# A change to a kernel

A Trainium2 kernel in Tile. Each change is traced through the code before it is run; then its result is given, and at the end why.

## The inputs

From the reference program:

~~~python
kernel_name = 'mk_adj_resnorm_d2_adj_128_4f014b'
~~~

The reference program's inputs, by name, type and shape:

~~~text
x: float32 [16, 1024, 128]
adj: float32 [16, 1024, 1024]
nodemask: float32 [16, 1024]
L0_gnn_weight: float32 [4, 128, 128]
L0_gnn_w_ih: float32 [4, 384, 128]
L0_gnn_w_hh: float32 [4, 384, 128]
L0_gnn_b_ih: float32 [4, 384]
L0_gnn_b_hh: float32 [4, 384]
L1_gnn_Wr1: float32 [128, 128]
L1_gnn_Wx1: float32 [128, 128]
L1_gnn_b1: float32 [128]
L1_gnn_g1: float32 [128]
L1_gnn_be1: float32 [128]
L1_gnn_Wr2: float32 [128, 128]
L1_gnn_Wx2: float32 [128, 128]
L1_gnn_b2: float32 [128]
L1_gnn_g2: float32 [128]
L1_gnn_be2: float32 [128]
L1_gnn_Wr3: float32 [128, 128]
L1_gnn_Wx3: float32 [128, 128]
L1_gnn_b3: float32 [128]
L1_gnn_g3: float32 [128]
L1_gnn_be3: float32 [128]
L1_gnn_Wl: float32 [384, 128]
L1_gnn_bl: float32 [128]
~~~

## The kernel

This version passes the check below. Parts that the changes do not touch are left out, as marked.

~~~python
from contextlib import ExitStack
import concourse.bass as bass
import concourse.tile as tile
from concourse import mybir
from concourse.masks import make_identity
from concourse._compat import with_exitstack
# ... lines 7 to 12 stand in the diff
ALU = mybir.AluOpType
AX = mybir.AxisListType
PSUM = bass.MemoryType.PSUM
DRAM = bass.MemoryType.DRAM
P = 128
B = 16
N = 1024
C = 128
NB = N // P
HF = 512
L0 = 4
ROW = 141
TAIL = 135
RKW = 144
MAGIC = 8388608.0
HALVES = 4194304.0
def rows_of(ap):
    return ap.rearrange("(k p) c -> p k c", p=P)
def bcast_row(ap_row, n):
    return bass.AP(tensor=ap_row.tensor, offset=ap_row.offset, ap=[[0, P], [1, n]])
class Dilate:
    def __init__(self, ctx, tc, cst, adj, not_r):
        self.tc, self.nc, self.cst, self.adj, self.not_r = tc, tc.nc, cst, adj, not_r
        nc = self.nc
        pool = lambda name, **k: ctx.enter_context(tc.tile_pool(name=name, **k))
        self.one = pool("d_one", bufs=1)
        self.two = pool("d_two", bufs=2)
        self.small = pool("d_small", bufs=3)
        self.dram = pool("d_dram", bufs=1, space=DRAM)
        self.ps = pool("d_ps", bufs=1, space=PSUM)
        self.removed = [self.dram.tile([N, N], BF, name=f"rt{b}") for b in range(B)]
        self.coef = self.one.tile([B, ROW], F32, name="coef")
        nc.vector.memset(self.coef, 1.0)
        nc.vector.memset(self.coef[:, TAIL + 1:TAIL + 2], -1.0)
        nc.vector.memset(self.coef[:, TAIL + 2:TAIL + 3], -0.5)
        nc.vector.memset(self.coef[:, TAIL + 5:TAIL + 6], 2.0)
        self.stage = self.one.tile([P, B, ROW], BF, name="stage")
        for i, v in ((1, -8.5), (2, 1.0), (3, MAGIC), (4, -MAGIC), (5, 0.0)):
            nc.vector.memset(self.stage[:, :, TAIL + i:TAIL + i + 1], v)
        self.counts = self.one.tile([P, B, NB], F32, name="counts")
        self.free = {}
    def load(self, k, b):
        nc, n0 = self.nc, k * P
        a = self.two.tile([P, N], F32, name="d_a")
        nc.sync.dma_start(a, self.adj[b, n0:n0 + P, :])
        ns = self.one.tile([P, N], U8, name=f"ns{b}")
        self.free[b] = ns
        nc.gpsimd.tensor_scalar(ns[:, n0:], a[:, n0:], 0.0, None, op0=ALU.is_le)
        if k:
            rt = self.two.tile([P, N], BF, name="d_rt")
            nc.sync.dma_start(rt[:, :n0], self.removed[b][n0:n0 + P, :n0])
            nc.vector.scalar_tensor_tensor(ns[:, :n0], a[:, :n0], 0.0, rt[:, :n0],
                                           op0=ALU.is_le, op1=ALU.max)
        nc.vector.tensor_reduce(self.counts[:, b, :], ns.rearrange("p (k j) -> p k j", k=NB),
                                axis=AX.X, op=ALU.add)
        nc.gpsimd.tensor_scalar(self.stage[:, b, k:k + P], ns[:, n0:n0 + P], -1.0, 1.0,
                                op0=ALU.mult, op1=ALU.add)
    def start_chain(self, k):
        nc, st = self.nc, self.stage
        if k:
            nc.vector.tensor_scalar(st[:, :, :k], self.counts[:, :, :k], -1.0, float(P),
                                    op0=ALU.mult, op1=ALU.add)
        if k + 1 < NB:
            nc.vector.tensor_scalar(st[:, :, k + P:TAIL], self.counts[:, :, k + 1:], -1.0, float(P),
                                    op0=ALU.mult, op1=ALU.add)
        nc.vector.tensor_copy(st[:, :, TAIL:TAIL + 1],
                              self.cst["first"][:, k, :].rearrange("p (b o) -> p b o", o=1))
        self.S = self.one.tile([B, P, ROW], BF, name="chain")
        for b in range(B):
            nc.sync.dma_start(self.S[b:b + 1], st[:, b, :])
        self.par = self.two.tile([B, P, 4], F32, name="par")
    def chain_step(self, k, t):
        nc, S = self.nc, self.S
        rk = self.small.tile([B, RKW], F32, name="d_rank")
        nc.vector.tensor_tensor_scan(rk[:, :ROW], self.coef, S[:, t, :], 0.0,
                                     op0=ALU.mult, op1=ALU.add)
# ... lines 89 to 96 left out
        lo, hi = k + t + 1, k + P
        x = self.small.tile([B, P], F32, name="d_x")
        y = self.small.tile([B, P], F32, name="d_y")
        r = self.small.tile([B, P], BF, name="d_r")
        nc.vector.tensor_scalar(x[:, :m], rk[:, lo:hi], q[:, 2:3], q[:, 0:1],
                                op0=ALU.subtract, op1=ALU.mult)
        nc.vector.scalar_tensor_tensor(y[:, :m], rk[:, lo:hi], q[:, 3:4], x[:, :m],
                                       op0=ALU.subtract, op1=ALU.mult)
        nc.vector.scalar_tensor_tensor(r[:, :m], y[:, :m], q[:, 1:2], S[:, t, lo:hi],
                                       op0=ALU.is_equal, op1=ALU.mult)
        col = S[:, t + 1:, k + t]
        nc.vector.scalar_tensor_tensor(col, r[:, :m], 0.0, col, op0=ALU.is_equal, op1=ALU.mult)
    def end_chain(self, k):
        nc = self.nc
        pt = self.ps.tile([P, 4, B], F32, name="d_tr")
        for i in range(4):
            nc.tensor.transpose(pt[:, i, :], self.par[:, :, i], self.cst["ident"][:B, :B])
        self.row = self.two.tile([P, 6, B], F32, name="d_row")
        row = self.row
        nc.vector.tensor_copy(row[:, :4, :], pt)
        nc.vector.scalar_tensor_tensor(row[:, 4, :], row[:, 2, :], -1.0, row[:, 0, :],
                                       op0=ALU.mult, op1=ALU.mult)
        nc.vector.tensor_scalar(row[:, 5, :], row[:, 3, :], -1.0, None, op0=ALU.mult)
        self.back = self.one.tile([P, B, P], BF, name="d_back")
        for b in range(B):
            nc.sync.dma_start(self.back[:, b, :], self.S[b:b + 1, :, k:k + P])
    def rank(self, k, b):
        nc, n0, row, ns = self.nc, k * P, self.row, self.free[b]
        nc.gpsimd.tensor_scalar(ns[:, n0:n0 + P], self.back[:, b, :], -1.0, 1.0,
                                op0=ALU.mult, op1=ALU.add)
        rk = self.two.tile([P, N], F32, name="d_rk")
        nc.vector.tensor_tensor_scan(rk, self.cst["one_col"].to_broadcast([P, N]), ns, 0.0,
                                     op0=ALU.add, op1=ALU.subtract)
        x = self.two.tile([P, N], BF, name="d_x1")
        y = self.two.tile([P, N], BF, name="d_x2")
        nc.scalar.activation(x, rk, AF.Identity, bias=row[:, 4, b:b + 1], scale=row[:, 0, b:b + 1])
        nc.scalar.activation(y, rk, AF.Identity, bias=row[:, 5, b:b + 1])
        nc.gpsimd.tensor_tensor(x, x, y, ALU.mult)
        return x
    def remove(self, k, b, x):
        nc, n0, row, ns = self.nc, k * P, self.row, self.free[b]
        nr = self.two.tile([P, N], BF, name="d_nr")
        nc.vector.scalar_tensor_tensor(nr, x, row[:, 1, b:b + 1], ns, op0=ALU.not_equal, op1=ALU.max)
        nc.sync.dma_start(self.not_r[b][n0:n0 + P, :], nr)
        later = NB - 1 - k
        if later:
            pt = self.ps.tile([P, NB - 1, P], BF, name="d_tr")
            for i in range(later):
                c0 = n0 + (i + 1) * P
                nc.tensor.transpose(pt[:, i, :], nr[:, c0:c0 + P], self.cst["ident_b"])
            rt = self.two.tile([P, NB - 1, P], BF, name="d_rt2")
            nc.scalar.activation(rt[:, :later, :], pt[:, :later, :], AF.Copy, bias=1.0, scale=-1.0)
            nc.sync.dma_start(rows_of(self.removed[b][n0 + P:, n0:n0 + P]), rt[:, :later, :])
    def steps(self):
        for b in range(B):
            self.load(0, b)
            yield 3.0
        for k in range(NB):
            self.start_chain(k)
            for t in range(P):
                self.chain_step(k, t)
                yield 1.9
            self.end_chain(k)
            x = {}
            for i in range(B + 3):
                if i < B:
                    x[i] = self.rank(k, i)
                if 1 <= i <= B:
                    self.remove(k, i - 1, x.pop(i - 1))
                if i >= 3 and k + 1 < NB:
                    self.load(k + 1, i - 3)
                yield 5.0
class Gru:
    def __init__(self, ctx, tc, cst, x, adj, weight, w_ih, w_hh, b_ih, b_hh, summed):
        self.tc, self.nc, self.cst = tc, tc.nc, cst
        self.x, self.adj, self.summed = x, adj, summed
        nc = self.nc
        pool = lambda name, **k: ctx.enter_context(tc.tile_pool(name=name, **k))
        self.one = pool("g_one", bufs=1)
        self.adjp = pool("g_adj", bufs=10)
        self.wk = pool("g_wk", bufs=2)
        self.ps1 = pool("g_ps1", bufs=1, space=PSUM)
        self.ps2 = pool("g_ps2", bufs=2, space=PSUM)
        self.ps3 = pool("g_ps3", bufs=3, space=PSUM)
        self.w = self.one.tile([C, L0, C], F32, name="gw")
        nc.sync.dma_start(self.w, weight.rearrange("l c d -> c l d"))
        self.wi = self.one.tile([C, L0, 3, C], F32, name="gwi")
        self.wh = self.one.tile([C, L0, 3, C], F32, name="gwh")
        for src, dst in ((w_ih, self.wi), (w_hh, self.wh)):
            for l in range(L0):
                t = self.wk.tile([C, 3, C], F32, name="g_w_in")
                nc.sync.dma_start(t, src[l].rearrange("(g p) c -> p g c", p=C))
                pt = self.ps2.tile([P, 4, P], F32, name="g_hw")
                for g in range(3):
                    nc.tensor.transpose(pt[:, g, :], t[:, g, :], cst["ident"])
                nc.vector.tensor_copy(dst[:, l], pt[:, :3, :])
        self.bi = self.one.tile([C, L0 * 3], F32, name="gbi")
        self.bh = self.one.tile([C, L0 * 3], F32, name="gbh")
        for src, dst in ((b_ih, self.bi), (b_hh, self.bh)):
            t = self.wk.tile([L0 * 3, C], F32, name="g_b_in")
            nc.sync.dma_start(t, src.rearrange("l (g c) -> (l g) c", c=C))
            pt = self.ps2.tile([P, 4, P], F32, name="g_hw")
            nc.tensor.transpose(pt[:, 0, :L0 * 3], t, cst["ident"][:L0 * 3, :L0 * 3])
            nc.vector.tensor_copy(dst, pt[:, 0, :L0 * 3])
        self.bs = self.one.tile([C, L0 * 3], F32, name="gbs")
        nc.vector.tensor_add(self.bs, self.bi, self.bh)
    def load_x(self, b):
        xr = self.one.tile([P, NB, C], F32, name="g_x")
        self.nc.sync.dma_start(xr, rows_of(self.x[b]))
        return xr
    def load_adj(self, b, j):
        a = self.adjp.tile([P, N], F32, name="g_a")
        self.nc.sync.dma_start(a, self.adj[b, j * P:(j + 1) * P, :])
        return a
    def steps(self):
        nc, cst = self.nc, self.cst
        nxt = [self.load_adj(0, j) for j in range(NB)]
        for b in range(B):
            xr, adj = self.load_x(b), nxt
            nxt = []
            h = []
            for f in range(2):
                pt = self.ps2.tile([P, 4, P], F32, name="g_hw")
                for i in range(4):
                    nc.tensor.transpose(pt[:, i, :], xr[:, 4 * f + i, :], cst["ident"])
                ht = self.wk.tile([C, HF], F32, name="g_h", bufs=5)
# ... lines 223 to 225 left out
            for l in range(L0):
                hw = []
                for f in range(2):
                    pt = self.ps2.tile([P, 4, C], F32, name="g_hw")
# ... lines 230 to 232 left out
                    ht = self.wk.tile([P, 4, C], F32, name="g_hws", bufs=3)
# ... lines 234 to 236 left out
                new = []
                for f in range(2):
                    cols = slice(f * HF, (f + 1) * HF)
                    pm = self.ps1.tile([C, HF], F32, name="g_m")
                    last = l == L0 - 1 and f == 1 and b + 1 < B
# ... lines 242 to 249 left out
                    gate = []
                    for g in range(2):
                        pg = self.ps3.tile([C, HF], F32, name="g_g")
# ... lines 253 to 258 left out
                    ph = self.ps3.tile([C, HF], F32, name="g_g")
                    nc.tensor.matmul(ph, self.wh[:, l, 2, :], h[f], start=True, stop=True)
                    px = self.ps3.tile([C, HF], F32, name="g_g")
# ... lines 262 to 273 left out
            for f in range(2):
                pt = self.ps2.tile([P, 4, P], F32, name="g_hw")
                for i in range(4):
                    nc.tensor.transpose(pt[:, i, :], h[f][:, i * P:(i + 1) * P], cst["ident"])
                for i in range(4):
                    k = 4 * f + i
                    nc.vector.scalar_tensor_tensor(xr[:, k, :], pt[:, i, :], cst["mask"][:, k, b:b + 1],
                                                   xr[:, k, :], op0=ALU.mult, op1=ALU.add)
            nc.sync.dma_start(rows_of(self.summed[b]), xr)
            yield 3.0
def interleave(streams):
    live = [[g, total, 0.0] for g, total in streams]
    while live:
        s = min(live, key=lambda s: s[2] / s[1])
        try:
            s[2] += next(s[0])
        except StopIteration:
            live.remove(s)
class Norm:
    def __init__(self, nc, pool, eps):
        self.nc, self.pool, self.eps = nc, pool, eps
# ... lines 295 to 308 left out
def sage_layers(ctx, tc, cst, adj, mask, not_r, summed, x1, W, vec, Wl, bl, out):
    nc = tc.nc
    ident = cst["ident"]
    pool = lambda name, c=ctx, **k: c.enter_context(tc.tile_pool(name=name, **k))
    one = pool("s_one", bufs=1)
    keep = pool("s_keep", bufs=1)
    wk = pool("s_wk", bufs=2)
# ... lines 316 to 342 left out
    def transposed(src, n, evac):
        pt = ps2.tile([P, 4, P], F32, name="s_tr")
        for i in range(4):
            nc.tensor.transpose(pt[:, i, :], src(i), ident)
        dst = wk.tile([P, 4, P], F32, name=n, bufs=3)
        evac(dst, pt)
        return dst
    def sage(l, b, rows, ht, at, rd, mf, stats, psa, pso):
# ... lines 351 to 356 left out
        for f in range(2):
# ... lines 358 to 365 left out
            bias = vt[:, 3 * l:3 * l + 1]
# ... lines 367 to 401 left out
    with ExitStack() as c1:
# ... lines 403 to 405 left out
        pse = pool("a_pse", c1, bufs=2, space=PSUM)
        psa = pool("a_psa", c1, bufs=1, space=PSUM)
        pso = pool("a_pso", c1, bufs=2, space=PSUM)
        stats = one.tile([C, 2 * B, 6], F32, name="bn_st0")
        for b in range(B):
            s = ld.tile([P, NB, C], F32, name="a_s")
            nc.sync.dma_start(s, rows_of(summed[b]))
            nr = []
            for f in range(2):
                t = nrp.tile([P, 4, N], BF, name="a_nr")
                nc.sync.dma_start(t, rows_of(not_r[b][f * HF:(f + 1) * HF, :]))
                nr.append(t)
            norm(s, s)
            nc.sync.dma_start(rows_of(x1[b]), s)
            ht = [transposed(lambda i: s[:, 4 * f + i, :], "s_t4",
                             lambda d, p: nc.scalar.copy(d, p)).rearrange("p a b -> p (a b)")
                  for f in range(2)]
            rows = [s[:, 4 * f:4 * f + 4, :] for f in range(2)]
            at4 = [atp.tile([P, 4, N], F32, name="a_at") for _ in range(2)]
            at = [at4[j // 4][:, j % 4, :] for j in range(NB)]
            for k in range(NB):
                a = ld.tile([P, N], F32, name="a_a")
                nc.sync.dma_start(a, adj[b, k * P:(k + 1) * P, :])
                nc.vector.scalar_tensor_tensor(a, a, 0.0, nr[k // 4][:, k % 4, :], op0=ALU.max, op1=ALU.mult)
                for f in range(2):
                    pe = pse.tile([P, 4, P], F32, name="a_pe")
                    for i in range(4):
                        j = 4 * f + i
                        nc.tensor.transpose(pe[:, i, :], a[:, j * P:(j + 1) * P], ident)
                    nc.vector.tensor_mul(at4[f][:, :, k * P:(k + 1) * P], pe,
                                         nr[f][:, :, k * P:(k + 1) * P])
            rd = wk.tile([P, N], F32, name="s_rd", bufs=1)
            for f in range(2):
                pd = pso.tile([P, HF], F32, name="s_o")
                for j in range(NB):
                    nc.tensor.matmul(pd, ones, at[j][:, f * HF:(f + 1) * HF],
                                     start=(j == 0), stop=(j == NB - 1))
                nc.vector.tensor_scalar(rd[:, f * HF:(f + 1) * HF], pd, 1.0, None, op0=ALU.max)
            nc.vector.reciprocal(rd, rd)
            nc.sync.dma_start(rdeg[b], rd[0:1, :])
            for f in range(2):
                nc.sync.dma_start(adj_t[b][4 * f:4 * f + 4].rearrange("k p n -> p k n"), at4[f])
            mf = row_tile("s_mf", mask[b])
            sage(0, b, rows, ht, at, rd, mf, stats, psa, pso)
# ... lines 450 to 452 left out
    def project(l, b, ht, pp):
        for f in range(2):
            po = pp.tile([C, HF], F32, name="s_p")
            nc.tensor.matmul(po, wl[:, l, :], ht[f], start=True, stop=True)
            if l == 0:
                if f == 0:
                    acc[b] = [acc_pool.tile([C, HF], F32, name=f"acc{b}_{g}") for g in range(2)]
                nc.scalar.copy(acc[b][f], po)
            else:
                nc.vector.tensor_add(acc[b][f], po, acc[b][f])
    with ExitStack() as c2:
        atp = pool("b_at", c2, bufs=8)
        psa = pool("b_psa", c2, bufs=1, space=PSUM)
        pso = pool("b_pso", c2, bufs=2, space=PSUM)
        psp = pool("b_psp", c2, bufs=1, space=PSUM)
        for l in (1, 2):
            stats = one.tile([C, 2 * B, 6], F32, name=f"bn_st{l}")
            for b in range(B):
                at = []
                for j in range(NB):
                    t = atp.tile([P, N], F32, name="b_at")
                    nc.sync.dma_start(t, adj_t[b][j])
                    at.append(t)
                rd = row_tile("s_rd", rdeg[b])
                mf = row_tile("s_mf", mask[b])
                ht = normed(b)
                rows = [transposed(lambda i: ht[f][:, i * P:(i + 1) * P], "s_t4",
                                   lambda d, p: nc.vector.tensor_copy(d, p)) for f in range(2)]
                project(l - 1, b, ht, psp)
                sage(l, b, rows, ht, at, rd, mf, stats, psa, pso)
            affine = batch_norm(l, stats)
    with ExitStack() as c3:
        ld = pool("c_ld", c3, bufs=2)
        psp = pool("c_psp", c3, bufs=2, space=PSUM)
        for b in range(B):
            s = ld.tile([P, NB, C], F32, name="c_x")
            nc.sync.dma_start(s, rows_of(x1[b]))
            ht = normed(b)
            project(2, b, ht, psp)
            for f in range(2):
                pt = ps2.tile([P, 4, P], F32, name="s_tr")
                for i in range(4):
                    nc.tensor.transpose(pt[:, i, :], acc[b][f][:, i * P:(i + 1) * P], ident)
                for i in range(4):
                    k = 4 * f + i
                    m = cst["mask"][:, k, b:b + 1]
                    y = wk.tile([P, C], F32, name="c_y")
                    nc.vector.scalar_tensor_tensor(y, pt[:, i, :], m, blb, op0=ALU.mult, op1=ALU.add)
                    nc.vector.scalar_tensor_tensor(s[:, k, :], y, m, s[:, k, :],
                                                   op0=ALU.mult, op1=ALU.add)
            norm(s, s)
            nc.sync.dma_start(rows_of(out[b]), s)
def make_consts(tc, one, wk, ps, nodemask):
    nc = tc.nc
    ident = one.tile([P, P], F32, name="ident")
    make_identity(nc, ident)
    ident_b = one.tile([P, P], BF, name="ident_b")
    nc.vector.tensor_copy(ident_b, ident)
    one_col = one.tile([P, 1], BF, name="one_col")
    nc.vector.memset(one_col, 1.0)
    nm = wk.tile([B, N], F32, name="nm_in")
    nc.sync.dma_start(nm, nodemask)
    pm = ps.tile([P, NB, B], F32, name="nm_ps")
    for k in range(NB):
        nc.tensor.transpose(pm[:, k, :], nm[:, k * P:(k + 1) * P], ident[:B, :B])
    mask = one.tile([P, NB, B], F32, name="mask")
    nc.vector.tensor_copy(mask, pm)
    t = wk.tile([P, NB, B], F32, name="nm_t")
    nc.vector.tensor_scalar(t, mask, 0.0, 4106.0, op0=ALU.is_equal, op1=ALU.mult)
    first = one.tile([P, NB, B], BF, name="first")
    nc.vector.tensor_scalar(first, t, -10.0, None, op0=ALU.add)
    return {"ident": ident, "ident_b": ident_b, "one_col": one_col, "mask": mask, "first": first}
class FixPoint:
    G = 4
    ROUNDS = 2
    def __init__(self, ctx, tc, cst, adj, not_r):
        self.tc, self.nc, self.cst, self.adj, self.not_r = tc, tc.nc, cst, adj, not_r
# ... lines 530 to 536 stand in the diff
        nc.vector.memset(tri, 1.0)
        nc.gpsimd.affine_select(tri, tri, pattern=[[1, P]], compare_op=ALU.is_ge, fill=0.0,
# ... lines 539 to 690 stand in the diff
        not_r = [dram.tile([N, N], BF, name=f"nr{b}") for b in range(B)]
        summed = [dram.tile([N, C], F32, name=f"sum{b}") for b in range(B)]
        x1 = [dram.tile([N, C], F32, name=f"x1_{b}") for b in range(B)]
        with ExitStack() as c:
            gru = Gru(c, tc, cst, x, adj, weight, w_ih, w_hh, b_ih, b_hh, summed)
            dil = Dilate(c, tc, cst, adj, not_r)
            c.enter_context(tc.manual_schedule(engines={mybir.EngineType.DVE}))
            interleave([(dil.steps(), 16 * 3.0 + NB * (P * 1.9 + (B + 3) * 5.0)),
                        (gru.steps(), B * (6.0 + L0 * 26.0))])
        sage_layers(ctx, tc, cst, adj, nodemask, not_r, summed, x1, W, vec, Wl, bl, out)
@with_exitstack
def kernel_body(ctx: ExitStack, tc: tile.TileContext, x, adj, nodemask,
                            weight, w_ih, w_hh, b_ih, b_hh, W, vec, Wl, bl, out):
    nc = tc.nc
    one = ctx.enter_context(tc.tile_pool(name="consts", bufs=1))
    with tc.tile_pool(name="c_wk", bufs=1) as wk, tc.tile_pool(name="c_ps", bufs=1, space=PSUM) as ps:
        cst = make_consts(tc, one, wk, ps, nodemask)
    with ExitStack() as ctx:
        dram = ctx.enter_context(tc.tile_pool(name="e_dram", bufs=1, space=DRAM))
        not_r = dram.tile([B, N, N], BF, name="e_nr")
# ... lines 711 to 720 stand in the diff
    again = nc.values_load(bad[0:1, 0:1], min_val=0, max_val=1,
                           skip_runtime_bounds_check_because="0 or 1 by is_gt")
    with tc.If(again > 0):
        general(tc, cst, x, adj, nodemask, weight, w_ih, w_hh, b_ih, b_hh, W, vec, Wl, bl, out)
_INS = (["x", "adj", "nodemask"]
        + [f"L0_gnn_{n}" for n in ("weight", "w_ih", "w_hh", "b_ih", "b_hh")]
        + [f"L1_gnn_{n}{i}" for i in (1, 2, 3) for n in ("Wr", "Wx", "b", "g", "be")]
        + ["L1_gnn_Wl", "L1_gnn_bl"])
def kernel(**inputs):
    import numpy as _np
    import concourse.bacc as _bacc
    from concourse.bass_utils import run_bass_kernel_spmd as _run
    nc = _bacc.Bacc("TRN2", target_bir_lowering=False, num_devices=1)
    arrays, ap = {}, {}
    for name in _INS:
        a = _np.ascontiguousarray(inputs[name])
        arrays[f"in_{name}_dram"] = a
        ap[name] = nc.dram_tensor(f"in_{name}_dram", a.shape, mybir.dt.from_np(a.dtype),
                                  kind="ExternalInput").ap()
    out = nc.dram_tensor("out_0_dram", (B, N, C), F32, kind="ExternalOutput").ap()
    with tile.TileContext(nc) as tc:
        kernel_body(
            tc, ap["x"], ap["adj"], ap["nodemask"],
            *[ap[f"L0_gnn_{n}"] for n in ("weight", "w_ih", "w_hh", "b_ih", "b_hh")],
            W=[ap[f"L1_gnn_{n}{i}"] for i in (1, 2, 3) for n in ("Wr", "Wx")],
            vec=[ap[f"L1_gnn_{n}{i}"] for i in (1, 2, 3) for n in ("b", "g", "be")],
            Wl=ap["L1_gnn_Wl"], bl=ap["L1_gnn_bl"], out=out)
    r = _run(nc, [arrays], core_ids=[0])
    return r.results[0]["out_0_dram"]
~~~

## The check

Each version is built for the chip and then run in the instruction-level simulator with its race detector on. The run must end, and the outputs must be finite and agree with the reference within bounds. A version can fail by a data race, a semaphore race, a deadlock, NaN or inf, wrong values, a read of memory that it has not written, or a refusal by the build. The simulator fills memory that was never written with NaN and refuses most reads of bytes that still belong to an earlier tile. Tile gives a tile its slot at its first write; tiles of one tag take their slots in the order in which the code first writes them, while other ready work may be reordered; a deadlock over slots is found when the kernel is built. The race detector takes semaphore waits and drains, with what follows from them, as order. Queue order serves between TensorE's matmuls and transposes, except in the row-tile case below; on another engine it does not order a compute instruction's write after an earlier compute instruction's read, whatever the distance. It also counts as data races, when nothing orders them, two engines on one PSUM bank and 32-partition quadrant, reads included; two matmuls from different row tiles of one tiling mode into one bank and quadrant; and two Pool instructions in which different Q7 cores both read or both write the same 16 partitions, the cores being counted from each operand's start partition. A wait on an engine's compute instruction covers its earlier compute instructions. Most reads of SBUF or PSUM bytes last written under another tensor's name are refused, padding included.

## Change 1, to the kernel above

~~~diff
--- before.py
+++ after.py
@@ -7,6 +7,7 @@
 F32 = mybir.dt.float32
 BF = mybir.dt.bfloat16
 F16 = mybir.dt.float16
+FR = mybir.dt.float32r
 I32 = mybir.dt.int32
 U8 = mybir.dt.uint8
 AF = mybir.ActivationFunctionType
@@ -530,7 +531,8 @@
         nc, G = self.nc, self.G
         pool = lambda name, **k: ctx.enter_context(tc.tile_pool(name=name, **k))
         self.one = pool("f_one", bufs=1)
-        self.two = pool("f_two", bufs=2)
+        self.rows = pool("f_rows", bufs=6)
+        self.wide = pool("f_wide", bufs=3)
         self.small = pool("f_small", bufs=2)
         self.ps = pool("f_ps", bufs=1, space=PSUM)
         tri = self.one.tile([P, P], F32, name="f_tri32")
@@ -539,152 +541,300 @@
                                 base=0, channel_multiplier=-1)
         self.tri = self.one.tile([P, P], BF, name="f_tri")
         nc.vector.tensor_copy(self.tri, tri)
-        self.none = self.one.tile([P, NB, B], F32, name="f_none")
-        nc.vector.tensor_scalar(self.none, cst["mask"], 0.0, None, op0=ALU.is_equal)
+        self.first = self.one.tile([P, NB, B], F32, name="f_first")
+        nc.vector.tensor_scalar(self.first, cst["mask"], 0.0, -8192.0, op0=ALU.is_equal, op1=ALU.mult)
         self.zero = self.one.tile([P, 1], F32, name="f_zero")
         nc.vector.memset(self.zero, 0.0)
+        self.const = self.one.tile([P, 3, G], F32, name="f_const")
+        for i, v in enumerate((0.0, 1.0, HALVES)):
+            nc.vector.memset(self.const[:, i, :], v)
         n = B // G * NB
-        self.bad = self.one.tile([P, 2, n], F32, name="f_bad")
+        self.bad_a = self.one.tile([P, B * NB], F32, name="f_bad_a")
+        self.bad_r = self.one.tile([P, n], F32, name="f_bad_r")
         self.i = 0
-    def load(self, k, b0):
-        a = self.two.tile([P, self.G, N], F32, name="f_a")
-        self.nc.sync.dma_start(
-            a, self.adj[b0:b0 + self.G, k * P:(k + 1) * P, :].rearrange("b p n -> p b n"))
-        return a
-    def check(self, a):
-        nc = self.nc
-        junk = self.one.tile([P, self.G, N], F16, name="f_u")
+        self.todo = [(k, b0) for b0 in range(0, B, G) for k in range(NB)]
+        self.loaded = {}
+    def load(self, c):
+        nc, i, g = self.nc, c // self.G, c % self.G
+        if i >= len(self.todo):
+            return
+        k, b0 = self.todo[i]
+        a = self.rows.tile([P, N], F32, name="f_a")
+        nc.sync.dma_start(a, self.adj[b0 + g, k * P:(k + 1) * P, :])
+        self.loaded[i, g] = a
+    def check(self, i, g, a):
+        nc, c = self.nc, i * self.G + g
+        junk = self.wide.tile([P, N], F16, name="f_u")
         nc.vector.scalar_tensor_tensor(junk, a, 0.0, a, op0=ALU.is_gt, op1=ALU.not_equal,
-                                       accum_out=self.bad[:, 0, self.i:self.i + 1])
-    def params(self, k, b0, num):
+                                       accum_out=self.bad_a[:, c:c + 1])
+    def params(self, num):
         nc, G = self.nc, self.G
         q = self.small.tile([P, 4, G], F32, name="f_q")
         t = self.small.tile([P, 2, G], F32, name="f_t")
-        nc.vector.tensor_scalar(t[:, 0, :], num, 0.25, 0.125, op0=ALU.mult, op1=ALU.add)
-        nc.vector.tensor_scalar(t[:, 0, :], t[:, 0, :], HALVES, -HALVES, op0=ALU.add, op1=ALU.add)
-        nc.vector.tensor_scalar(q[:, 0, :], num, 10.5, None, op0=ALU.is_gt)
-        nc.vector.tensor_mul(t[:, 0, :], t[:, 0, :], q[:, 0, :])
-        nc.vector.tensor_scalar(q[:, 1, :], t[:, 0, :], -3.0, None, op0=ALU.mult)
-        nc.vector.scalar_tensor_tensor(t[:, 1, :], num, 1.5, self.none[:, k, b0:b0 + G],
-                                       op0=ALU.is_le, op1=ALU.max)
-        nc.vector.scalar_tensor_tensor(q[:, 2, :], t[:, 1, :], -4096.0, t[:, 0, :],
-                                       op0=ALU.mult, op1=ALU.add)
+        zero, one, halves = (self.const[:, i, :] for i in range(3))
+        stt = nc.vector.scalar_tensor_tensor
+        stt(t[:, 0, :], num, 0.25 + 2.0 ** -14, halves, op0=ALU.mult, op1=ALU.add)
+        stt(q[:, 0, :], num, 10.5, one, op0=ALU.is_gt, op1=ALU.mult)
+        stt(t[:, 1, :], t[:, 0, :], HALVES, q[:, 0, :], op0=ALU.subtract, op1=ALU.mult)
+        stt(q[:, 1, :], t[:, 1, :], -3.0, zero, op0=ALU.mult, op1=ALU.add)
+        stt(q[:, 2, :], num, 1.5, t[:, 1, :], op0=ALU.is_le, op1=ALU.max)
         return q
-    def block(self, k, b0, a, later):
-        nc, G, n0 = self.nc, self.G, k * P
+    def block(self, i):
+        nc, G = self.nc, self.G
+        k, b0 = self.todo[i]
+        n0 = k * P
         diag = slice(n0, n0 + P)
-        self.check(a)
-        low = self.two.tile([P, G, P], BF, name="f_low")
-        nc.gpsimd.affine_select(low, a[:, :, diag], pattern=[[0, G], [-1, P]], compare_op=ALU.is_gt,
-                                fill=0.0, base=0, channel_multiplier=1)
+        a = [self.loaded.pop((i, g)) for g in range(G)]
+        ident = self.cst["ident_b"]
+        low = self.small.tile([P, G, P], BF, name="f_low")
+        for g in range(G):
+            nc.gpsimd.affine_select(low[:, g, :], a[g][:, diag], pattern=[[-1, P]],
+                                    compare_op=ALU.is_gt, fill=0.0, base=0, channel_multiplier=1)
         pt = self.ps.tile([P, NB, P], BF, name="f_tr")
         for g in range(G):
-            nc.tensor.transpose(pt[:, g, :], low[:, g, :], self.cst["ident_b"])
-        up = self.two.tile([P, G, P], BF, name="f_up")
-        nc.scalar.copy(up, pt[:, :G, :])
-        yield 4.5
-        rank = self.one.tile([P, G, N + 1], F32, name="f_rank")
-        nc.vector.memset(rank[:, :, 0:1], 0.0)
+            nc.tensor.transpose(pt[:, g, :], low[:, g, :], ident)
+        both = self.small.tile([P, G, P], BF, name="f_both")
         for g in range(G):
+            nc.vector.tensor_mul(both[:, g, :], a[g][:, diag], pt[:, g, :])
+        yield 1.2
+        rank = self.one.tile([P, G, N + 2], F16, name="f_rank")
+        for g in range(G):
+            if g >= G // 2:
+                self.check(i, g, a[g])
             if k:
+                rt = self.wide.tile([P, NB - 1, P], BF, name="f_rt")
+                nc.sync.dma_start(rt[:, :k, :],
+                                  self.not_r[b0 + g, :n0, diag].rearrange("(j p) n -> p j n", p=P))
                 pt = self.ps.tile([P, NB, P], BF, name="f_tr")
                 for j in range(k):
-                    nc.tensor.transpose(pt[:, j, :], later[j][:, g, n0 - (j + 1) * P:n0 - j * P],
-                                        self.cst["ident_b"])
-                nc.vector.tensor_mul(a[:, g, :n0], a[:, g, :n0], pt[:, :k, :].rearrange("p k n -> p (k n)"))
-            nc.vector.tensor_tensor_scan(rank[:, g, 1:], self.zero.to_broadcast([P, N]), a[:, g, :],
-                                         0.0, op0=ALU.add, op1=ALU.add)
-            yield 2.6 + 0.08 * k
-        num = rank[:, :, N]
-        q = self.params(k, b0, num)
+                    nc.tensor.transpose(pt[:, j, :], rt[:, j, :], ident)
+                nc.vector.tensor_mul(a[g][:, :n0], a[g][:, :n0], pt[:, :k, :].rearrange("p k n -> p (k n)"))
+            start = self.first[:, k, b0 + g:b0 + g + 1]
+            nc.vector.tensor_copy(rank[:, g, 0:1], start)
+            nc.vector.tensor_tensor_scan(rank[:, g, 1:N + 1], self.zero.to_broadcast([P, N]), a[g],
+                                         start, op0=ALU.add, op1=ALU.add)
+            yield 2.6 + 0.13 * k + 1.2 * (g // 2)
+        q = self.params(rank[:, :, N])
         rd = rank[:, :, n0 + 1:n0 + 1 + P]
-        dn = None
         for r in range(self.ROUNDS):
             u = self.small.tile([P, G, P], F16, name="f_ud")
             for g in range(G):
                 nc.scalar.activation(u[:, g, :], rd[:, g, :], AF.Abs, bias=q[:, 1, g:g + 1],
                                      scale=q[:, 0, g:g + 1])
-            yield 1.5
+            if i + 1 < len(self.todo):
+                self.check(i + 1, r, self.loaded[i + 1, r])
+            yield 2.0
             x = self.small.tile([P, G, P], BF, name="f_x")
             for g in range(G):
-                nc.vector.scalar_tensor_tensor(x[:, g, :], u[:, g, :], q[:, 2, g:g + 1], a[:, g, diag],
+                nc.vector.scalar_tensor_tensor(x[:, g, :], u[:, g, :], q[:, 2, g:g + 1], both[:, g, :],
                                                op0=ALU.is_equal, op1=ALU.mult)
-            nc.vector.tensor_mul(x, x, up)
             pd = self.ps.tile([P, G, P], F32, name="f_pd")
             for g in range(G):
                 nc.tensor.matmul(pd[:, g, :], x[:, g, :], self.tri, start=True, stop=True)
-            yield 1.5
+            yield 1.2
             last = r == self.ROUNDS - 1
-            new = rank[:, :, n0 + 1:n0 + 1 + P] if last else self.small.tile([P, G, P], F32, name="f_rd")
-            dn = self.small.tile([P, G], F32, name="f_dn")
-            nc.vector.tensor_copy(dn, pd[:, :, P - 1])
             num = self.small.tile([P, G], F32, name="f_num")
-            nc.vector.tensor_sub(num, rank[:, :, N], dn)
+            nc.vector.tensor_sub(num, rank[:, :, N], pd[:, :, P - 1])
+            q1 = self.params(num)
+            if last and k + 1 < NB:
+                dn = self.small.tile([P, G], F32, name="f_dn")
+                nc.vector.tensor_mul(dn, pd[:, :, P - 1], q1[:, 0, :])
+                nc.vector.tensor_sub(q1[:, 3, :], q1[:, 1, :], dn)
+            new = rd if last else self.small.tile([P, G, P], F16, name="f_rd")
+            if last:
+                new = rank[:, :, n0 + 1:n0 + 1 + P]
             nc.vector.tensor_sub(new, rank[:, :, n0 + 1:n0 + 1 + P], pd)
-            q = self.params(k, b0, num)
-            rd = new
-            yield 2.5
-        if k + 1 < NB:
-            nc.vector.tensor_mul(dn, dn, q[:, 0, :])
-            nc.vector.tensor_sub(q[:, 3, :], q[:, 1, :], dn)
-        u = self.one.tile([P, G, N], F16, name="f_u")
+            q, rd = q1, new
+            yield 2.0
+        s = self.small.tile([P, G, P], BF, name="f_s")
         for g in range(G):
-            nc.scalar.activation(u[:, g, :n0 + P], rank[:, g, 1:1 + n0 + P], AF.Abs,
+            u = self.wide.tile([P, N], F16, name="f_u")
+            nc.scalar.activation(u[:, :n0 + P], rank[:, g, 1:1 + n0 + P], AF.Abs,
                                  bias=q[:, 1, g:g + 1], scale=q[:, 0, g:g + 1])
             if k + 1 < NB:
-                nc.scalar.activation(u[:, g, n0 + P:], rank[:, g, 1 + n0 + P:], AF.Abs,
+                nc.scalar.activation(u[:, n0 + P:], rank[:, g, 1 + n0 + P:N + 1], AF.Abs,
                                      bias=q[:, 3, g:g + 1], scale=q[:, 0, g:g + 1])
-        nc.vector.tensor_sub(a[:, :, diag], rank[:, :, n0 + 1:n0 + 1 + P], rank[:, :, n0:n0 + P])
-        left = self.two.tile([P, G, N], BF, name="f_left")
-        if k + 1 < NB:
-            right = self.one.tile([P, G, N - n0 - P], BF, name=f"f_right{k}")
-            later.append(right)
-        yield 1.0
-        for g in range(G):
-            nc.vector.scalar_tensor_tensor(left[:, g, :n0 + P], u[:, g, :n0 + P], q[:, 2, g:g + 1],
-                                           a[:, g, :n0 + P], op0=ALU.not_equal, op1=ALU.is_ge)
-            if k + 1 < NB:
-                nc.vector.scalar_tensor_tensor(right[:, g, :], u[:, g, n0 + P:], q[:, 2, g:g + 1],
-                                               a[:, g, n0 + P:], op0=ALU.not_equal, op1=ALU.is_ge)
-            yield 1.4
-        to = lambda lo, hi: self.not_r[b0:b0 + G, n0:n0 + P, lo:hi].rearrange("b p n -> p b n")
-        nc.sync.dma_start(to(0, n0 + P), left[:, :, :n0 + P])
-        if k + 1 < NB:
-            nc.sync.dma_start(to(n0 + P, N), right)
-        s = self.small.tile([P, G, P], BF, name="f_s")
-        nc.gpsimd.tensor_tensor(s, left[:, :, diag], up, ALU.mult)
+            nr = self.wide.tile([P, N], BF, name="f_nr")
+            nc.vector.scalar_tensor_tensor(nr, u, q[:, 2, g:g + 1], a[g],
+                                           op0=ALU.not_equal, op1=ALU.is_ge)
+            nc.sync.dma_start(self.not_r[b0 + g, n0:n0 + P, :], nr)
+            nc.gpsimd.tensor_tensor(s[:, g, :], nr[:, diag], both[:, g, :], ALU.mult)
+            self.load(G * i + g + 6)
+            yield 1.2
         nc.gpsimd.tensor_tensor(s, s, x, ALU.add)
-        self.pending = (s, up, self.i)
-        self.i += 1
+        self.pending = (s, both, i)
     def settled(self):
-        s, up, i = self.pending
+        s, both, i = self.pending
         junk = self.small.tile([P, self.G, P], F16, name="f_ud")
-        self.nc.vector.scalar_tensor_tensor(junk, s, 1.0, up, op0=ALU.mult, op1=ALU.not_equal,
-                                            accum_out=self.bad[:, 1, i:i + 1])
+        self.nc.vector.scalar_tensor_tensor(junk, s, 1.0, both, op0=ALU.mult, op1=ALU.not_equal,
+                                            accum_out=self.bad_r[:, i:i + 1])
     def steps(self):
-        todo = [(k, b0) for b0 in range(0, B, self.G) for k in range(NB)]
-        nxt = self.load(*todo[0])
-        for i, (k, b0) in enumerate(todo):
-            a = nxt
-            if not k:
-                later = []
-            if i + 1 < len(todo):
-                nxt = self.load(*todo[i + 1])
-            yield from self.block(k, b0, a, later)
+        for c in range(6):
+            self.load(c)
+        for g in range(2):
+            self.check(0, g, self.loaded[0, g])
+            yield 1.2
+        for i in range(len(self.todo)):
+            yield from self.block(i)
             self.settled()
             yield 0.7
     def flag(self, one):
         nc = self.nc
-        t = self.small.tile([P, 1], F32, name="f_sum")
-        nc.vector.tensor_reduce(t, self.bad.rearrange("p a b -> p (a b)"), axis=AX.X, op=ALU.max)
+        t = self.small.tile([P, 2], F32, name="f_sum")
+        nc.vector.tensor_reduce(t[:, 0:1], self.bad_a, axis=AX.X, op=ALU.max)
+        nc.vector.tensor_reduce(t[:, 1:2], self.bad_r, axis=AX.X, op=ALU.max)
+        nc.vector.tensor_max(t[:, 0:1], t[:, 0:1], t[:, 1:2])
         nc.vector.tensor_scalar(t, t, 0.0, None, op0=ALU.not_equal)
         pt = self.ps.tile([P, self.G, P], F32, name="f_pd")
         col = self.small.tile([P, 1], F32, name="f_col")
         nc.vector.memset(col, 1.0)
-        nc.tensor.matmul(pt[:1, 0, 0:1], t, col, start=True, stop=True)
+        nc.tensor.matmul(pt[:1, 0, 0:1], t[:, 0:1], col, start=True, stop=True)
         f = one.tile([1, 1], I32, name="f_flag")
         nc.vector.tensor_scalar(f, pt[:1, 0, 0:1], 0.5, None, op0=ALU.is_gt)
         return f
+class Gated:
+    def __init__(self, ctx, tc, cst, x, adj, weight, w_ih, w_hh, b_ih, b_hh, summed):
+        self.tc, self.nc, self.cst = tc, tc.nc, cst
+        self.x, self.adj, self.summed = x, adj, summed
+        nc = self.nc
+        pool = lambda name, **k: ctx.enter_context(tc.tile_pool(name=name, **k))
+        self.one = pool("h_one", bufs=1)
+        self.adjp = pool("h_adj", bufs=18)
+        self.wk = pool("h_wk", bufs=2)
+        self.ps1 = pool("h_ps1", bufs=1, space=PSUM)
+        self.ps3 = pool("h_ps3", bufs=3, space=PSUM)
+        self.wi = self.one.tile([C, L0, 3, C], F32, name="h_wi")
+        self.wh = self.one.tile([C, L0, 3, C], F32, name="h_wh")
+        self.bi = self.one.tile([C, L0 * 3], F32, name="h_bi")
+        self.bh = self.one.tile([C, L0 * 3], F32, name="h_bh")
+        self.bs = self.one.tile([C, L0 * 3], F32, name="h_bs")
+        self.prepare(weight, w_ih, w_hh, b_ih, b_hh)
+    def prepare(self, weight, w_ih, w_hh, b_ih, b_hh):
+        nc, ident = self.nc, self.cst["ident"]
+        tr = lambda: self.ps1.tile([P, 4, P], F32, name="h_tr")
+        for l in range(L0):
+            w = self.wk.tile([C, 1, C], F32, name="h_w")
+            nc.sync.dma_start(w[:, 0, :], weight[l])
+            pt = tr()
+            nc.tensor.transpose(pt[:, 0, :], w[:, 0, :], ident)
+            wt = self.wk.tile([C, C], F32, name="h_wt")
+            nc.vector.tensor_copy(wt, pt[:, 0, :])
+            for src, dst in ((w_ih, self.wi), (w_hh, self.wh)):
+                t = self.wk.tile([C, 3, C], F32, name="h_w_in")
+                nc.sync.dma_start(t, src[l].rearrange("(g p) c -> p g c", p=C))
+                pt = tr()
+                for g in range(3):
+                    nc.tensor.transpose(pt[:, g, :], t[:, g, :], ident)
+                nc.vector.tensor_copy(dst[:, l], pt[:, :3, :])
+            pt = tr()
+            nc.tensor.matmul(pt[:, :3, :], wt, self.wi[:, l], start=True, stop=True)
+            nc.vector.tensor_copy(self.wi[:, l], pt[:, :3, :])
+        for src, dst in ((b_ih, self.bi), (b_hh, self.bh)):
+            t = self.wk.tile([L0 * 3, C], F32, name="h_b_in")
+            nc.sync.dma_start(t, src.rearrange("l (g c) -> (l g) c", c=C))
+            pt = tr()
+            nc.tensor.transpose(pt[:, 0, :L0 * 3], t, ident[:L0 * 3, :L0 * 3])
+            nc.vector.tensor_copy(dst, pt[:, 0, :L0 * 3])
+        nc.vector.tensor_add(self.bs, self.bi, self.bh)
+    def load_adj(self, b, j):
+        a = self.adjp.tile([P, N], FR, name="h_a")
+        self.nc.gpsimd.dma_start(a, self.adj[b, j * P:(j + 1) * P, :])
+        return a
+    def graph(self, b, s):
+        nc, cst = self.nc, self.cst
+        wk, ident = self.wk, cst["ident"]
+        xr = wk.tile([P, NB, C], F32, name=f"h_x{s}", bufs=1)
+        nc.sync.dma_start(xr, rows_of(self.x[b]))
+        adj = [self.load_adj(b, j) for j in range(NB)]
+        hi = wk.tile([P, NB, C], FR, name=f"h_hi{s}", bufs=1)
+        lo = wk.tile([P, NB, C], FR, name=f"h_lo{s}", bufs=1)
+        ht = wk.tile([C, N], F32, name=f"h_h{s}", bufs=1)
+        half = [slice(f * HF, (f + 1) * HF) for f in range(2)]
+        rows = [slice(4 * f, 4 * f + 4) for f in range(2)]
+        for f in range(2):
+            pt = self.ps1.tile([P, 4, P], F32, name="h_tr")
+            for i in range(4):
+                nc.tensor.transpose(pt[:, i, :], xr[:, 4 * f + i, :], ident)
+            nc.scalar.copy(ht[:, half[f]], pt.rearrange("p a b -> p (a b)"))
+        for l in range(L0):
+            for f in range(2):
+                if l:
+                    src = self.ps1.tile([P, 4, P], F32, name="h_tr")
+                    for i in range(4):
+                        k = 4 * f + i
+                        nc.tensor.transpose(src[:, i, :], ht[:, k * P:(k + 1) * P], ident)
+                else:
+                    src = xr[:, rows[f], :]
+                nc.scalar.copy(hi[:, rows[f], :], src)
+                nc.vector.tensor_sub(lo[:, rows[f], :], src, hi[:, rows[f], :].bitcast(F32))
+            yield 1.5
+            pm = [self.ps1.tile([C, HF], F32, name=f"h_m{f}") for f in range(2)]
+            for j in range(NB):
+                for part in (hi, lo):
+                    for f in range(2):
+                        nc.tensor.matmul(pm[f], part[:, j, :], adj[j][:, half[f]],
+                                         start=(j == 0 and part is hi), stop=(j == NB - 1 and part is lo))
+            ms = []
+            for f in range(2):
+                m = wk.tile([C, HF], F32, name="h_ms")
+                nc.scalar.copy(m, pm[f])
+                ms.append(m)
+            for f in range(2):
+                h, m = ht[:, half[f]], ms[f]
+                bias = lambda t, g: t[:, 3 * l + g:3 * l + g + 1]
+                w = lambda t, g: t[:, l, g, :]
+                def gate(*mm):
+                    pg = self.ps3.tile([C, HF], F32, name="h_g")
+                    for i, (lhs, rhs) in enumerate(mm):
+                        nc.tensor.matmul(pg, lhs, rhs, start=(i == 0), stop=(i == len(mm) - 1))
+                    return pg
+                r = wk.tile([C, HF], F32, name="h_r")
+                z = wk.tile([C, HF], F32, name="h_z")
+                zh = wk.tile([C, HF], F32, name="h_zh")
+                pr = gate((w(self.wh, 0), h), (w(self.wi, 0), m))
+                nc.scalar.activation(r, pr, AF.Sigmoid, bias=bias(self.bs, 0))
+                ph = gate((w(self.wh, 2), h))
+                nc.vector.scalar_tensor_tensor(r, ph, bias(self.bh, 2), r, op0=ALU.add, op1=ALU.mult)
+                px = gate((w(self.wi, 2), m))
+                nc.vector.tensor_add(r, px, r)
+                nc.scalar.activation(r, r, AF.Tanh, bias=bias(self.bi, 2))
+                pz = gate((w(self.wh, 1), h), (w(self.wi, 1), m))
+                nc.scalar.activation(z, pz, AF.Sigmoid, bias=bias(self.bs, 1))
+                nc.gpsimd.tensor_tensor(zh, z, h, ALU.mult)
+                nc.vector.scalar_tensor_tensor(z, z, 1.0, r, op0=ALU.subtract, op1=ALU.mult)
+                nc.gpsimd.tensor_tensor(h, zh, z, ALU.subtract)
+                yield 2.1
+        for f in range(2):
+            pt = self.ps1.tile([P, 4, P], F32, name="h_tr")
+            for i in range(4):
+                k = 4 * f + i
+                nc.tensor.transpose(pt[:, i, :], ht[:, k * P:(k + 1) * P], ident)
+            for i in range(4):
+                k = 4 * f + i
+                nc.vector.scalar_tensor_tensor(xr[:, k, :], pt[:, i, :], cst["mask"][:, k, b:b + 1],
+                                               xr[:, k, :], op0=ALU.mult, op1=ALU.add)
+        nc.sync.dma_start(rows_of(self.summed[b]), xr)
+        yield 2.8
+    def stream(self, s):
+        for b in range(s, B, 2):
+            for i, t in enumerate(self.graph(b, s)):
+                yield t, i % 3 == 2 or i == 3 * L0
+    def steps(self):
+        live = [self.stream(0), self.stream(1)]
+        turn, lead = 0, 2
+        while live:
+            s = live[turn % len(live)]
+            for t, end in s:
+                yield t
+                if end:
+                    break
+            else:
+                live.remove(s)
+                continue
+            if lead:
+                lead -= 1
+            else:
+                turn += 1
 def general(tc, cst, x, adj, nodemask, weight, w_ih, w_hh, b_ih, b_hh, W, vec, Wl, bl, out):
     with ExitStack() as ctx:
         dram = ctx.enter_context(tc.tile_pool(name="dram", bufs=1, space=DRAM))
@@ -711,10 +861,10 @@
         summed = [dram.tile([N, C], F32, name=f"e_sum{b}") for b in range(B)]
         x1 = [dram.tile([N, C], F32, name=f"e_x1_{b}") for b in range(B)]
         with ExitStack() as c:
-            gru = Gru(c, tc, cst, x, adj, weight, w_ih, w_hh, b_ih, b_hh, summed)
+            gru = Gated(c, tc, cst, x, adj, weight, w_ih, w_hh, b_ih, b_hh, summed)
             fix = FixPoint(c, tc, cst, adj, not_r)
             c.enter_context(tc.manual_schedule(engines={mybir.EngineType.DVE}))
-            interleave([(fix.steps(), B // fix.G * NB * 32.0), (gru.steps(), B * (6.0 + L0 * 26.0))])
+            interleave([(fix.steps(), B // fix.G * NB * 29.0), (gru.steps(), B * (2.8 + L0 * 5.7))])
             bad = fix.flag(one)
         sage_layers(ctx, tc, cst, adj, nodemask, [not_r[b] for b in range(B)], summed, x1, W, vec,
                     Wl, bl, out)
~~~

### Trace

1. Hunks in order.
 - `FR` is float32r.
 - `FixPoint` pools become `f_one` (1), `f_rows` (6), `f_wide` (3), `f_small` (2) and `f_ps`. New constants are `first` and `const`; the flags split into `bad_a` [P,128] and `bad_r` [P,32].
 - `load`/`check` work per row tile `f_a` [P,N]. `params` uses only `scalar_tensor_tensor`.
 - `block` gets `both`, an F16 `f_rank` [P,4,1026], a DRAM re-read `f_rt`, and one `f_nr` per graph. `flag` reduces two tiles.
 - `Gated` replaces `Gru`: `h_adj` 18 slots in FR, hi/lo split, `h_tr`, `h_m0`, `h_m1`, `h_g`.
 - The interleave weights change.

2. PSUM banks. `h_tr`, `h_m0`, `h_m1` take 3; `h_g` takes 3; `f_tr` is 8*128*2 = 2048 bytes, 1; `f_pd` is 4*128*4 = 2048 bytes, 1. The total is 8 of 8. `c_ps` has left its `with` before these pools open, so it fits exactly.

3. SBUF bytes per partition.
 - Gated: `h_adj` 18*4096 = 73728. `h_one` is 12288 plus three small tiles at 64, 12480. `h_wk`: `h_w` 1024, `h_wt` 1024, `h_w_in` 3072, `h_b_in` 1024, x/hi/lo/h for two streams 32768, ms/r/z/zh 16384; 55296. Sum 141504.
 - FixPoint: `f_one` 512+256+512+32+64+512+128+8224 = 10240. `f_rows` 24576. `f_wide` 6144+5376+6144 = 17664. `f_small` six tags at 2048 plus about 512, 12800. Sum 65280.
 - Constants: about 1600.
 - Total about 208384. The Trainium skill puts usable space at about 208 KiB, 212992 bytes. About 4600 bytes remain on the printed tiles. Lines 711 to 720 are only partly printed, so an extra pool there is not counted.

4. Row-tile rotation. `for c in range(6): self.load(c)` fills tiles 0 to 5. Block 0 pops 0 to 3 and checks 4 and 5 as `self.loaded[1, r]`; its tail loads 6 to 9. Block i loads 4i+6 to 4i+9, so block i+1 (4i+4 to 4i+7) finds 4i+4 and 4i+5 from block i-1 and 4i+6, 4i+7 from block i. Tile c+6 takes the slot of tile c after the `nr` instruction, the last reader of `a[g]`. For block 31 `load` returns early, and the check of `i + 1` is guarded. There is no slot cycle and no missing key.

5. Flag coverage. Is every column of `bad_a` written? Graphs 0 and 1 of block 0 are checked in `steps`, later ones by `self.check(i + 1, r, ...)` for r = 0, 1, and graphs 2 and 3 under `if g >= G // 2`. That is 128 columns. Each check precedes the in-place `tensor_mul(a[g][:, :n0], ...)`, so it sees raw adjacency. `bad_r` gets one column per block, 32.

6. DRAM re-read. `rt` reads `self.not_r[b0 + g, :n0, diag]`, written by earlier blocks of the same group from `nr`. Is the store ordered before the load? Both name one DRAM tile and Tile derives the semaphore wait from the overlap. For k = 1, j = 0 the transposed entry [n,0,p] is not_r[p, 128+n], which multiplies a[n,p]; this is the right index. Only `rt[:, :k, :]` is read, all written. At k = 7 it fills all seven blocks.

7. The removed diagonal update. The old code put rank differences into `a[:, :, diag]`; now `nr` uses the raw diagonal. Which entries differ? Before its own turn, row p can lose column j in the diagonal block only to an earlier row, j < p. There `nr` may become 0 where it was 1, but the symmetric entry is already 0, and the later pass multiplies by both `nr` rows and their transpose. `s` uses `both`, nonzero only for j > p, and later blocks read only columns to the right. The products are unchanged.

8. `params` arithmetic. `0.25 + 2.0 ** -14` added to 2^22 rounds at 0.5. For num = 11: 2.75067 rounds to 3.0, as 2.875 did. For num = 1024: 256.0625 rounds to 256. At num = 13: 3.2508 goes up to 3.5, as 3.375 did. For 1.5 < num <= 10.5, q0 = q1 = q2 = 0. For num <= 1.5, q2 = 1 while u = 0, so nothing is selected. Masked rows start at -8192, num is negative, q2 = 1 and u = 0; the F16 rounding near -8192 is harmless. Unmasked ranks are integers up to 1024, exact in F16, and |rank - 3t| stays at or below 768 in halves, also exact.

9. `f_rank` reads. Column 0 gets `start`; `rank[:, g, 1:N + 1]` is written by the scan; column N+1 is never read, since the last slice ends at N + 1. Is the F16 scan output legal? The engine computes in fp32, and the initial operand is a [P,1] F32 column. Whether the builder treats an F16 scan as low-precision accumulation is something the Trainium skill does not say; this stays a residual risk.

10. Rounds. In round 0 `new` is `f_rd`; in round 1 it is the diagonal of `rank`. `num` reads `rank[:, :, N]` before that write, which matters at k = 7, where column N is in the diagonal. `q1[:, 3, :]` is written when k + 1 < NB and read under the same condition. `f_q` has three allocations per block over 2 slots; the third reuses the first after its last reader in round 0. Each VectorE instruction here has at most one PSUM tensor input.

11. Gated preparation. `wt` is W transposed, so `matmul(pt, wt, self.wi)` gives W times wi in [C,3,C], 384 columns in one bank. The copy back to `self.wi` follows through the PSUM dependency.

12. float32r. `self.nc.gpsimd.dma_start(a, ...)` converts F32 to FR; the Trainium skill has casting DMA issued from GpSimd, and this one is. `hi` is written as FR by ScalarE and `lo` as FR by VectorE from `src - hi`, so both matmul operands have rounded producers. The bitcast reads the same tile name. Adjacency 0/1 is exact in FR; anything else sets the flag and the F32 path reruns. hi plus lo keeps the error small.

13. Gated slots. Two live graphs use 16 of 18 `h_adj` tiles; a stream starts its next graph after finishing the last. Turns end at i = 2, 5, 8, 11 and 12, so `h_ms` (2) is consumed within a turn. `h_g` holds pr, ph, px; pz takes pr's slot after the sigmoid. DVE order is the code order, in which every slot's release precedes its reuse, so no cycle appears. `pm[0]` and `pm[1]` are separate banks with one `start` each. GRU algebra z*h - (z-1)*r is correct.

14. GpSimd additions touch SBUF only, all from partition 0, so each core stays on its own partitions. `settled` reads `s` on VectorE under Tile's dependency.

15. No step ends in a failure. The riskiest new access is the DRAM read of `not_r` by `rt`, closed by the single tracked tile written by `nc.sync.dma_start(self.not_r[b0 + g, n0:n0 + P, :], nr)`. Remaining doubt lies with a build refusal over the F16 scan or the SBUF margin. The forecast is a pass.

Verdict before the run: it passes the check (chance of passing: 77 in 100).

### Result

The version passed the check. It also gave the right result on a Trainium2 chip.

## Why change 1 passed

A near version deadlocked:

~~~text
DeadlockException: Deadlock detected!
Tile f_a_294 (needed by I-295, InstDMACopy from kernel.py::561) is waiting for a slot of tag 'f_a' (without tag= or offset=, a tile's tag is its name) of pool 'f_rows' (bufs=6); all of that tag's slots are held by f_a_282, f_a_284, f_a_286, f_a_288, f_a_290, f_a_292.
Tile h_x0_1487 (needed by I-1488, InstDMACopy from kernel.py::747) is waiting for a slot of tag 'h_x0' (without tag= or offset=, a tile's tag is its name) of pool 'h_wk' (bufs=1); all of that tag's slots are held by h_x0_300.
[cut]
~~~

From that version to this one (the hunks that bear on the fault; 2 others are left out):

~~~diff
--- before.py
+++ after.py
@@ -599,4 +600,6 @@
         rank = self.one.tile([P, G, N + 2], F16, name="f_rank")
         for g in range(G):
+            if g >= G // 2:
+                self.check(i, g, a[g])
             if k:
                 rt = self.wide.tile([P, NB - 1, P], BF, name="f_rt")
@@ -619,8 +622,7 @@
                 nc.scalar.activation(u[:, g, :], rd[:, g, :], AF.Abs, bias=q[:, 1, g:g + 1],
                                      scale=q[:, 0, g:g + 1])
-            for g in ((0, 1), (2, 3))[r]:
-                if (i + 1, g) in self.loaded:
-                    self.check(i + 1, g)
-            yield 3.2
+            if i + 1 < len(self.todo):
+                self.check(i + 1, r, self.loaded[i + 1, r])
+            yield 2.0
             x = self.small.tile([P, G, P], BF, name="f_x")
             for g in range(G):
@@ -658,6 +660,5 @@
             nc.sync.dma_start(self.not_r[b0 + g, n0:n0 + P, :], nr)
             nc.gpsimd.tensor_tensor(s[:, g, :], nr[:, diag], both[:, g, :], ALU.mult)
-            if i + 2 < len(self.todo):
-                self.load(i + 2, g)
+            self.load(G * i + g + 6)
             yield 1.2
         nc.gpsimd.tensor_tensor(s, s, x, ALU.add)
@@ -669,9 +670,8 @@
                                             accum_out=self.bad_r[:, i:i + 1])
     def steps(self):
-        for i in range(2):
-            for g in range(self.G):
-                self.load(i, g)
-        for g in range(self.G):
-            self.check(0, g)
+        for c in range(6):
+            self.load(c)
+        for g in range(2):
+            self.check(0, g, self.loaded[0, g])
             yield 1.2
         for i in range(len(self.todo)):
~~~

The place that could most easily have broken is the six-slot tag `f_a`. `manual_schedule` on DVE makes VectorE run in code order, so no check may wait for a tile whose slot is freed by a later VectorE instruction.

The near version loaded eight tiles at the start into six slots. The seventh, load (1, 2), is `f_a_294`; the six held tiles, `f_a_282` to `f_a_292`, are graphs 0 to 3 of block 0 and graphs 0 and 1 of block 1. Block 0's round 1 issued checks of (1, 2) and (1, 3), from `((0, 1), (2, 3))[r]`. Those stand ahead of the `nr` instructions, the last readers of block 0's tiles, so the load waits for a release queued behind a check that waits for the load. The `h_x0_1487` line is likely a knock-on, since its holder's last update also runs on VectorE; no run isolates it.

This version starts with `for c in range(6)`, checks only graphs `r` = 0 and 1 of the next block early, and checks graphs 2 and 3 inside their own block under `if g >= G // 2`. `self.load(G * i + g + 6)` then follows the `nr` that last reads tile 4i+g, whose slot it takes. The deciding rule comes from the code order and the message.

The trace in hindsight. Step 4 decided it: it ran the six-slot rotation, showed that block i+1 has tiles 4i+4 and 4i+5 when block i checks them, and closed the cycle with the `nr` instruction as last reader. One statement is false, in step 3, on lines 711 to 720. The 208384-byte sum, the eight banks, the 128 columns and the turn ends 2, 5, 8, 11 and 12 all recount. The result settles the doubts of steps 3 and 9: the build found room and accepted the F16 scan. Step 3 calls lines 711 to 720 only partly printed, but the last hunk of the diff prints all ten: beside `Gated` and `FixPoint` they open no pool, and `sage_layers` is called after the `with` that holds those two has closed. Step 12's "keeps the error small" was an estimate; the comparison passed, on the chip too.

To carry over. When a change prefetches tiles into a rotating tag while one engine is held to code order, count the slots at each early read: the load it waits for must not need a slot whose last reader stands later on that same engine.
